# A change to a kernel

A Trainium2 kernel in Tile for eight cores. Each change is traced through the code before it is run; then its result is given, and at the end why.

## The inputs

From the reference program:

~~~python
kernel_name = 'mk_sandwich_d1_jaxref_r8_8caa69'
~~~

The reference program's inputs, by name, type and shape, before any split over the cores:

~~~text
L0_attn_x: bfloat16 [16, 256, 128]
L0_attn_fw_in_w: bfloat16 [512, 128]
L0_attn_fw_conv_w: bfloat16 [256, 1, 4]
L0_attn_fw_conv_b: bfloat16 [256]
L0_attn_fw_xproj_w: bfloat16 [40, 256]
L0_attn_fw_dt_w: bfloat16 [256, 8]
L0_attn_fw_dt_b: bfloat16 [256]
L0_attn_fw_Alog: bfloat16 [256, 16]
L0_attn_fw_Dp: bfloat16 [256]
L0_attn_fw_out_w: bfloat16 [128, 256]
L0_attn_bw_in_w: bfloat16 [512, 128]
L0_attn_bw_conv_w: bfloat16 [256, 1, 4]
L0_attn_bw_conv_b: bfloat16 [256]
L0_attn_bw_xproj_w: bfloat16 [40, 256]
L0_attn_bw_dt_w: bfloat16 [256, 8]
L0_attn_bw_dt_b: bfloat16 [256]
L0_attn_bw_Alog: bfloat16 [256, 16]
L0_attn_bw_Dp: bfloat16 [256]
L0_attn_bw_out_w: bfloat16 [128, 256]
L0_attn_proj_w: bfloat16 [128, 256]
L0_attn_proj_b: bfloat16 [128]
L0_attn_ln_w: bfloat16 [128]
L0_attn_ln_b: bfloat16 [128]
L0_ffn_w1_w: bfloat16 [512, 128]
L0_ffn_w1_s: bfloat16 [512]
L0_ffn_w2_w: bfloat16 [512, 128]
L0_ffn_w2_s: bfloat16 [512]
L0_ffn_h1_w: bfloat16 [512, 512]
L0_ffn_h1_s: bfloat16 [512]
L0_ffn_h2_w: bfloat16 [512, 512]
L0_ffn_h2_s: bfloat16 [512]
L0_ffn_w3_w: bfloat16 [128, 512]
L0_ffn_w3_s: bfloat16 [128]
~~~

## The kernel

This version passes the check below.

~~~python
import numpy as np
import concourse.bass as bass
from concourse import mybir
AF = mybir.ActivationFunctionType
ALU = mybir.AluOpType
BF = mybir.dt.bfloat16
F32 = mybir.dt.float32
EPS = 1e-5
def input_shard_spec():
    return {"L0_attn_x": (("core_a", "core_b", "hbm"), None, None)}
def kernel(tc, ins, outs):
    from contextlib import ExitStack
    with ExitStack() as es:
        es.enter_context(tc.manual_schedule(engines={mybir.EngineType.Activation, mybir.EngineType.DVE, mybir.EngineType.Pool, mybir.EngineType.PE}))
        body(tc, ins, outs, es)
def body(tc, ins, outs, es):
    nc = tc.nc
    out = outs[0]
    V, S, G, T = nc.vector, nc.scalar, nc.gpsimd, nc.tensor
    A = lambda k: ins["L0_attn_" + k]
    W = lambda k: ins["L0_ffn_" + k]
    DIRS = ("fw", "bw")
    cp = es.enter_context(tc.sbuf_pool(name="cst", bufs=1))
    wp = es.enter_context(tc.sbuf_pool(name="wrk", bufs=2))
    pp = es.enter_context(tc.psum_pool(name="ps", bufs=2))
    dp = es.enter_context(tc.tile_pool(name="dr", bufs=1, space=bass.MemoryType.DRAM))
    def ct(shape, dt, name):
        return cp.tile(shape, dt, name=name)
    x = ct([128, 2, 2, 128], BF, "x")
    ident = ct([128, 128], BF, "ident")
    inw, convw, cvec, alog, xpw, dtw, outw = {}, {}, {}, {}, {}, {}, {}
    for d in DIRS:
        inw[d] = ct([128, 4, 128], BF, "inw" + d)
        convw[d] = ct([128, 2, 4], BF, "convw" + d)
        cvec[d] = ct([128, 3, 2], BF, "cvec" + d)
        xpw[d] = ct([40, 256], BF, "xpw" + d)
        dtw[d] = ct([128, 2, 8], BF, "dtw" + d)
        alog[d] = ct([128, 2, 16], BF, "alog" + d)
        outw[d] = ct([128, 256], BF, "outw" + d)
    def ld(eng, dst, src):
        eng.dma_start(out=dst, in_=src)
    def load(d, what, eng=None):
        eng = eng or nc.sync
        if what == "convw":
            ld(eng, convw[d][:], A(d + "_conv_w")[:, :, :].rearrange("(h p) o k -> p h (o k)", p=128))
        elif what == "inw":
            ld(eng, inw[d][:, 0:2], A(d + "_in_w")[0:256, :].rearrange("(b p) i -> p b i", p=128))
        elif what == "inz":
            ld(eng, inw[d][:, 2:4], A(d + "_in_w")[256:512, :].rearrange("(b p) i -> p b i", p=128))
        elif what == "alog":
            ld(eng, alog[d][:], A(d + "_Alog")[:, :].rearrange("(h p) n -> p h n", p=128))
        elif what == "xpw":
            ld(eng, xpw[d][:], A(d + "_xproj_w")[:, :])
        elif what == "dtw":
            ld(eng, dtw[d][:], A(d + "_dt_w")[:, :].rearrange("(h p) r -> p h r", p=128))
        else:
            for j, nm in enumerate(("_conv_b", "_dt_b", "_Dp")):
                ld(eng, cvec[d][:, j, :], A(d + nm)[:].rearrange("(h p) -> p h", p=128))
    spm = tc.manual_schedule(engines={mybir.EngineType.SP})
    spm.__enter__()
    load("fw", "inw", nc.scalar)
    load("fw", "convw")
    ld(nc.sync, x[:, 0], A("x")[0, :, :].rearrange("(p t) d -> p t d", t=2))
    ld(nc.sync, x[:, 1], A("x")[1, :, :].rearrange("(t p) d -> p t d", t=2))
    load("fw", "alog")
    load("fw", "xpw")
    load("fw", "dtw")
    load("fw", "cvec")
    load("bw", "convw")
    load("bw", "inw")
    load("bw", "inz")
    load("fw", "inz")
    load("bw", "xpw")
    load("bw", "dtw")
    load("bw", "cvec")
    load("bw", "alog")
    one = ct([128, 1], F32, "one")
    junk = ct([128, 1], F32, "junk")
    wz = ct([128, 256], F32, "wz")
    mhalf = ct([128, 4], F32, "mhalf")
    ones1 = ct([1, 128], BF, "ones1")
    xT = ct([128, 2, 262], BF, "xT")
    Ebw = ct([128, 4, 128, 16], BF, "Ebw")
    Ed = dp.tile([4, 128, 2048], BF, name="Ed")
    Ed2 = dp.tile([4, 128, 1024], BF, name="Ed2")
    mask = ct([128, 128, 4], BF, "mask")
    NB = 8
    dAt = [ct([128, 2, 4, 256], F32, f"dA{i}") for i in range(4)]
    dA = [dAt[i // 2][:, i % 2] for i in range(NB)]
    V.memset(one[:], 1.0)
    V.memset(wz[:], 0.0)
    V.memset(mhalf[:], -0.5)
    V.memset(xT[:, :, 0:3], 0.0)
    V.memset(xT[:, :, 259:262], 0.0)
    V.memset(ones1[:], 1.0)
    V.memset(Ebw[:, 0], 0.0)
    wzb = wz[:].bitcast(BF)
    S.activation(junk[:], one[:], AF.Exp)
    G.memset(ident[:], 0.0)
    G.affine_select(out=ident[:], in_=ident[:], compare_op=ALU.not_equal, fill=1.0, base=0,
                    pattern=[[-1, 128]], channel_multiplier=1)
    G.tensor_copy(mask[:], ident[:].unsqueeze(2).broadcast_to([128, 128, 4]))
    for a in dA:
        G.memset(a[:, :, 0:1], 0.0)
    def warm(k, n=512, tag="y"):
        for _ in range(k):
            pj = pp.tile([128, 512], F32, name="pj", tag=tag)
            T.matmul(pj[:, :n], lhsT=wzb[:, :128], rhs=wzb[:, :n], start=True, stop=True)
    def rstd_of(mv, k, nm):
        ve = wp.tile([128, k], F32, name="ve", tag="ve")
        V.tensor_scalar_add(ve[:], mv[:, :, 1], EPS)
        rs = wp.tile([128, k], F32, name="rs", tag="rs" + nm)
        G.tensor_tensor(rs[:], ve[:], mhalf[:, :k], ALU.pow)
        return rs
    def stats(srcs, nm):
        k = len(srcs)
        mv = wp.tile([128, k, 2], F32, name="mv", tag="mv" + nm)
        for i, s_ in enumerate(srcs):
            st = wp.tile([128, 6], F32, name="st", tag="st", bufs=4)
            V.bn_stats(st[:], s_)
            V.bn_aggr(mv[:, i, :], st[:])
        return mv, rstd_of(mv, k, nm)
    def tok(s, t):
        return slice(t, 256, 2) if s == 0 else slice(t * 128, (t + 1) * 128)
    dtTs = {}
    cvf, negA, WK, WZ, xpT, WcT, dks = {}, {}, {}, {}, {}, {}, {}
    def prep_a(d):
        na = ct([128, 2, 16], F32, "na" + d)
        S.activation(na[:], alog[d][:], AF.Exp)
        negA[d] = ct([128, 2, 16], F32, "negA" + d)
        G.tensor_scalar(negA[d][:], na[:], -1.0, 0.0, ALU.mult, ALU.add)
    def prep_c(d):
        cvf[d] = ct([128, 3, 2], F32, "cvf" + d)
        G.tensor_copy(cvf[d][:], cvec[d][:])
    def prep_dk(d, h, eng):
        dk = wp.tile([128, 4, 128], BF, name="dk", tag="dk")
        eng.tensor_tensor(dk[:], ident[:].unsqueeze(1).broadcast_to([128, 4, 128]),
                          convw[d][:, h, :].unsqueeze(2).broadcast_to([128, 4, 128]), ALU.mult)
        dks[d, h] = dk
    def prep_w(d, h, evac, tag):
        if d not in WK:
            WK[d] = ct([128, 2, 4, 128], BF, "WK" + d)
        pw = pp.tile([128, 4, 128], F32, name="pw", tag=tag)
        T.matmul(pw[:], lhsT=inw[d][:, h, :], rhs=dks[d, h][:], start=True, stop=True)
        evac(WK[d][:, h], pw[:])
    def prep_x0(d, e1, e2, tag="m"):
        pz = pp.tile([128, 128 + 512], BF, name="pz", tag=tag)
        for h in range(2):
            T.transpose(pz[:8, 128 + h * 128:256 + h * 128], dtw[d][:, h, :], ident[:])
        for h in range(2):
            T.transpose(pz[:, h * 40:h * 40 + 40], xpw[d][:, h * 128:(h + 1) * 128], ident[:40, :40])
        dtT = ct([8, 256], BF, "dtT" + d)
        e1(dtT[:], pz[:8, 128:384])
        xpT[d] = ct([128, 2, 40], BF, "xpT" + d)
        e2(xpT[d][:], pz[:, 0:80].rearrange("p (h c) -> p h c", h=2))
        dtTs[d] = dtT
    def prep_x1(d, tag="m"):
        dtT = dtTs[d]
        pc = pp.tile([128, 2, 256], F32, name="pc", tag=tag)
        for h in range(2):
            T.matmul(pc[:, h, :], lhsT=xpw[d][0:8, h * 128:(h + 1) * 128], rhs=dtT[:], start=True, stop=True)
        WcT[d] = ct([128, 2, 256], BF, "WcT" + d)
        return pc
    def prep_z(d, evac, tag="m"):
        pz = pp.tile([128, 2, 128], BF, name="pzz", tag=tag)
        for h in range(2):
            T.transpose(pz[:, h, :], inw[d][:, 2 + h, :], ident[:])
        WZ[d] = ct([128, 2, 128], BF, "WZ" + d)
        evac(WZ[d][:], pz[:])
    u, zs, delta, Cb, duT = {}, {}, {}, {}, {}
    def conv(d, h, tag):
        pu = pp.tile([128, 2, 256], F32, name="pu", tag=tag)
        for k in range(4):
            o = k if d == "fw" else 6 - k
            T.matmul(pu[:], lhsT=WK[d][:, h, k, :], rhs=xT[:, :, o:o + 256], start=(k == 0), stop=(k == 3))
        return pu
    def usilu(d, h, pu):
        u[d, h] = ct([128, 2, 256], BF, f"u{d}{h}")
        S.activation(u[d, h][:], pu[:], AF.Silu, bias=cvf[d][:, 0, h:h + 1])
    def zproj(d, h, tag):
        pz = pp.tile([128, 2, 256], F32, name="pzp", tag=tag)
        T.matmul(pz[:], lhsT=WZ[d][:, h, :], rhs=xT[:, :, 3:259], start=True, stop=True)
        return pz
    def zsilu(d, h, pz):
        zs[d, h] = ct([128, 2, 256], BF, f"zs{d}{h}")
        S.activation(zs[d, h][:], pz[:], AF.Silu)
    def bproj(d, tag):
        pb = pp.tile([128, 4, 16], F32, name="pb", tag=tag)
        for i in range(4):
            s, t = divmod(i, 2)
            for h in range(2):
                T.matmul(pb[:, i, :], lhsT=u[d, h][:, s, t * 128:(t + 1) * 128], rhs=xpT[d][:, h, 8:24], start=(h == 0), stop=(h == 1))
        bt = ct([128, 4, 16], BF, "bt" + d)
        V.tensor_copy(bt[:], pb[:])
        return bt
    def cproj(d, evac):
        pc = pp.tile([128, 512], F32, name="pC", tag="m")
        for h in range(2):
            T.matmul(pc[:16, :], lhsT=xpT[d][:, h, 24:40], rhs=u[d, h][:], start=(h == 0), stop=(h == 1))
        cs = ct([16, 512], BF, "cs" + d)
        evac(cs[:], pc[:16, :])
        cd = dp.tile([16, 512], BF, name="cd" + d)
        nc.sync.dma_start(out=cd[:], in_=cs[:])
        Cb[d] = ct([128, 16, 512], BF, "Cb" + d)
        return cd
    def cload(d, cd, q):
        nc.sync.dma_start(out=Cb[d][:, q * 4:q * 4 + 4, :], in_=cd[q * 4:q * 4 + 4, :].unsqueeze(0).broadcast_to([128, 4, 512]))
    def ediag(bt):
        ed = Ed[:]
        nc.sync.dma_start(out=bass.AP(ed.tensor, ed.offset, [[2064, 128], [128 * 2048, 4], [1, 16]]), in_=bt[:])
    def dproj(d, h, tag):
        pd = pp.tile([128, 512], F32, name="pd", tag=tag)
        for h2 in range(2):
            T.matmul(pd[:], lhsT=WcT[d][:, h2, h * 128:(h + 1) * 128], rhs=u[d, h2][:], start=(h2 == 0), stop=(h2 == 1))
        return pd
    def dsoft(d, h, pd):
        delta[d, h] = ct([128, 2, 256], F32, f"delta{d}{h}")
        S.activation(delta[d, h][:].rearrange("p s l -> p (s l)"), pd[:], AF.Softplus, bias=cvf[d][:, 1, h:h + 1])
    def du_mul(d, h):
        du = wp.tile([128, 2, 256], BF, name="du", tag="du", bufs=2)
        V.tensor_mul(du[:], delta[d, h][:], u[d, h][:])
        return du
    def du_tr(d, h, du, evac, tag):
        pt = pp.tile([128, 4, 128], BF, name="pt", tag=tag)
        for i in range(4):
            s, t = divmod(i, 2)
            T.transpose(pt[:, i, :], du[:, s, t * 128:(t + 1) * 128], ident[:])
        duT[d, h] = ct([128, 4, 128], BF, f"duT{d}{h}")
        evac(duT[d, h][:], pt[:])
    DpD = {}
    def prep_dp(d):
        DpD[d] = ct([128, 2, 128], BF, "DpD" + d)
        for h in range(2):
            G.tensor_scalar(DpD[d][:, h, :], ident[:], cvf[d][:, 2, h:h + 1], 0.0, ALU.mult, ALU.add)
    def table(f):
        S.activation(junk[:], one[:], f)
    VC, SC = V.tensor_copy, S.copy
    warm(7)
    def ln1_n(s):
        mv, rs = ms[s]
        xns[s] = []
        for t in range(2):
            xn = wp.tile([128, 128], BF, name="xn", tag="xn", bufs=4)
            V.tensor_scalar(xn[:], x[:, s, t, :], mv[:, t, 0:1], rs[:, t:t + 1], ALU.subtract, ALU.mult)
            xns[s].append(xn)
    def ln1_t(s):
        pT = pp.tile([128, 2, 128], BF, name="pT", tag="m")
        for t in range(2):
            T.transpose(pT[:, t, :], xns[s][t][:], ident[:])
        xns[s] = pT
    def ln1_e(s):
        pT = xns[s]
        if s == 0:
            VC(xT[:, s, 3:259].rearrange("i (p t) -> i t p", t=2), pT[:])
        else:
            VC(xT[:, s, 3:259], pT[:].rearrange("i t p -> i (t p)"))
    def conv_s(d, s, h):
        for k in range(4):
            o = k if d == "fw" else 6 - k
            T.matmul(pus[h][:, s, :], lhsT=WK[d][:, h, k, :], rhs=xT[:, s, o:o + 256], start=(k == 0), stop=(k == 3),
                     skip_group_check=True)
    prep_dk("fw", 0, V)
    prep_dk("fw", 1, G)
    ms = [stats([x[:, s, t, :] for t in range(2)], "l1") for s in range(2)]
    prep_w("fw", 0, SC, "dbu")
    prep_w("fw", 1, SC, "dbu")
    prep_a("fw")
    table(AF.Silu)
    prep_c("fw")
    prep_x0("fw", VC, VC)
    pcw = prep_x1("fw")
    SC(WcT["fw"][:], pcw[:])
    xns = {}
    ln1_n(0)
    ln1_t(0)
    ln1_n(1)
    ln1_t(1)
    ln1_e(0)
    ln1_e(1)
    pus = [pp.tile([128, 2, 256], F32, name="pu", tag="dbu") for h in range(2)]
    for h in range(2):
        for sq in range(2):
            conv_s("fw", sq, h)
    for h in range(2):
        usilu("fw", h, pus[h])
    prep_dk("bw", 0, G)
    prep_dk("bw", 1, G)
    prep_c("bw")
    prep_dp("fw")
    prep_w("bw", 0, VC, "y")
    prep_w("bw", 1, VC, "y")
    table(AF.Softplus)
    pd = [dproj("fw", 0, "m")]
    bt = bproj("fw", "y")
    pd.append(dproj("fw", 1, "dbu"))
    for h in range(2):
        dsoft("fw", h, pd[h])
    Efw = wp.tile([128, 4096], BF, name="Efw", tag="ea", bufs=1)[:].rearrange("p (q i l n) -> p q i l n", q=2, i=4, n=4)
    Efw2 = wp.tile([128, 4096], BF, name="Efw2", tag="eb", bufs=1)[:].rearrange("p (i l n) -> p i l n", i=4, n=8)
    def efw(eng, q, a=0, b=4):
        eng.tensor_tensor(Efw[:, q, :, :, a:b], mask[:, :, a:b].unsqueeze(1).broadcast_to([128, 4, 128, b - a]),
                          bt[:, :, q * 4 + a:q * 4 + b].unsqueeze(2).broadcast_to([128, 4, 128, b - a]), ALU.mult)
    for i in range(4):
        nc.sync.dma_start(out=Ed2[i], in_=Ebw[:, 0, :64, :].rearrange("p l n -> p (l n)"))
    cdf = cproj("fw", VC)
    cload("fw", cdf, 0)
    ed2 = Ed2[:]
    nc.sync.dma_start(out=bass.AP(ed2.tensor, ed2.offset, [[1032, 128], [128 * 1024, 4], [1, 8]]), in_=bt[:, :, 8:16])
    cload("fw", cdf, 1)
    nc.sync.dma_start(out=Efw2.rearrange("p i l n -> p i (l n)"), in_=Ed2[:].rearrange("i p c -> p i c"))
    cload("fw", cdf, 2)
    cload("fw", cdf, 3)
    for i in range(4):
        nc.sync.dma_start(out=Ed[i], in_=Ebw[:, 0].rearrange("p l n -> p (l n)"))
    table(AF.Exp)
    efw(G, 1)
    ex = {}
    ex["u0"] = conv("bw", 0, "m")
    du0 = du_mul("fw", 0)
    efw(V, 0)
    du_tr("fw", 0, du0, VC, "y")
    prep_dp("bw")
    for d in DIRS:
        ld(nc.sync, outw[d][:], A(d + "_out_w")[:, :])
    projw = ct([128, 256], BF, "projw")
    ld(nc.sync, projw[:], A("proj_w")[:, :])
    projb = ct([1, 128], BF, "projb")
    ld(nc.sync, projb[:], A("proj_b")[:].unsqueeze(0))
    lnwb = ct([128, 2, 128], BF, "lnwb")
    ld(nc.sync, lnwb[:, 0, :], A("ln_w")[:].unsqueeze(0).broadcast_to([128, 128]))
    ld(nc.sync, lnwb[:, 1, :], A("ln_b")[:].unsqueeze(0).broadcast_to([128, 128]))
    w12 = ct([128, 2, 4, 128], BF, "w12")
    h12 = wp.tile([128, 2, 4, 512], BF, name="h12", tag="big", bufs=1)
    w3 = ct([128, 512], BF, "w3")
    sv = ct([128, 4, 4], BF, "sv")
    s3 = ct([128, 1], BF, "s3")
    for j, nm in enumerate(("w1", "w2")):
        ld(nc.sync, w12[:, j], W(nm + "_w")[:, :].rearrange("(b p) i -> p b i", p=128))
    for j, nm in enumerate(("h1", "h2")):
        ld(nc.sync, h12[:, j], W(nm + "_w")[:, :].rearrange("(b p) i -> p b i", p=128))
    ld(nc.sync, w3[:], W("w3_w")[:, :])
    for j, nm in enumerate(("w1", "w2", "h1", "h2")):
        ld(nc.sync, sv[:, j, :], W(nm + "_s")[:].rearrange("(b p) -> p b", p=128))
    ld(nc.sync, s3[:], W("w3_s")[:].unsqueeze(1))
    spm.__exit__(None, None, None)
    prT = ct([128, 2, 128], BF, "prT")
    prS = ct([128, 128], BF, "prS")
    Wo = {}
    svf = ct([128, 4, 4], F32, "svf")
    w12T = ct([128, 2, 4, 128], BF, "w12T")
    h12T = ct([128, 2, 4, 512], BF, "h12T")
    w3T = ct([128, 4, 128], BF, "w3T")
    def wt(p4, dst, nm):
        p = pp.tile([128, 4, 128], BF, name="p" + nm, tag="m")
        for b, src in enumerate(p4):
            T.transpose(p[:, b, :], src, ident[:])
        S.copy(dst, p[:, :len(p4), :])
    def prep_pr():
        wt([projw[:, i * 128:(i + 1) * 128] for i in range(2)], prT[:], "pr")
        G.tensor_add(prS[:], prT[:, 0, :], prT[:, 1, :])
    def prep_o(i):
        d = DIRS[i]
        pw = pp.tile([128, 2, 128], F32, name="pwo", tag="m")
        for h in range(2):
            T.matmul(pw[:, h, :], lhsT=outw[d][:, h * 128:(h + 1) * 128], rhs=prT[:, i, :], start=True, stop=True)
        Wo[d] = ct([128, 2, 128], BF, "Wo" + d)
        S.copy(Wo[d][:], pw[:])
    def prep_s():
        G.tensor_copy(svf[:], sv[:])
        G.tensor_scalar(svf[:, 0, :], svf[:, 0, :], 0.5, 0.0, ALU.mult, ALU.add)
        G.tensor_tensor(svf[:, 1, :], svf[:, 1, :], svf[:, 0, :], ALU.mult)
        s3f = ct([128, 1], F32, "s3f")
        G.tensor_copy(s3f[:], s3[:])
        G.tensor_scalar(w3[:], w3[:], s3f[:], 0.0, ALU.mult, ALU.add)
        for b in range(4):
            G.tensor_scalar(w12[:, 1, b, :], w12[:, 1, b, :], svf[:, 1, b:b + 1], 0.0, ALU.mult, ALU.add)
    def ffn_w(i):
        if i < 2:
            wt([w12[:, i, b, :] for b in range(4)], w12T[:, i], "w12")
        elif i < 10:
            j, kb = divmod(i - 2, 4)
            wt([h12[:, j, b, kb * 128:(kb + 1) * 128] for b in range(4)], h12T[:, j, kb, :].rearrange("p (b o) -> p b o", b=4), "h12")
        else:
            wt([w3[:, b * 128:(b + 1) * 128] for b in range(4)], w3T[:], "w3")
    yps, yg, pbs, hhs, gs = {}, {}, {}, {}, {}
    chunks = [("fw", 0, h, c) for h in range(2) for c in range(8)] + \
             [("bw", 0, h, c) for h in range(2) for c in range(4)] + \
             [("hf", t, h, c) for t in (1, 0) for h in range(2) for c in range(2)]
    LAST = len(chunks) - 1
    def exps(i):
        d, s, h, c = chunks[i]
        a = dA[i % NB]
        if d == "fw":
            av = a.rearrange("p (s n) l -> p s n l", s=2)
            for n in range(2):
                S.activation(av[:, :, n, 1:256], delta[d, h][:, :, 1:256], AF.Exp, scale=negA[d][:, h, c * 2 + n:c * 2 + n + 1])
        else:
            if chunks[i - NB][0] == "fw":
                G.memset(a[:, :, 255:256], 0.0)
            for n in range(4):
                S.activation(a[:, n, 0:255], delta[d, h][:, s, 0:255], AF.Exp, scale=negA[d][:, h, c * 4 + n:c * 4 + n + 1])
    def pair_view(k):
        return dAt[k][:].rearrange("p u n l -> p u (n l)").rearrange("p u (n l) -> p u n l", l=128)
    def exps_pair(k):
        h, c = divmod(k, 2)
        av = pair_view(k)
        for n in range(8):
            S.activation(av[:, :, n, :], delta["bw", h][:, 1, :].rearrange("p (u l) -> p u l", u=2), AF.Exp,
                         scale=negA["bw"][:, h, c * 8 + n:c * 8 + n + 1])
        G.memset(av[:, 1, :, 127:128], 0.0)
    carry = {}
    def carry_in(k):
        av = pair_view(k)
        cy = wp.tile([128, 8], BF, name="cy", tag="cy", bufs=2)
        G.tensor_tensor(cy[:], av[:, 0, :, 127], hhs[24 + k][:].rearrange("p (n l) -> p n l", l=128)[:, :, 0], ALU.mult)
        G.memset(av[:, 0, :, 127:128], 0.0)
        carry[k] = cy
    def da_of(i):
        if i < 24:
            return dA[i % NB].rearrange("p n l -> p (n l)")
        return dAt[(i - 24) % 4][:, 1 if i < 28 else 0].rearrange("p n l -> p (n l)")
    def dbu(i, fill=True):
        d, s, h, c = chunks[i]
        if d == "fw":
            pb = pp.tile([128, 2, 2, 256], F32, name="pbu", tag="dbu")
            n0 = c * 2
            for s in range(2):
                for t in range(2):
                    e = Efw[:, n0 // 4, s * 2 + t, :, n0 % 4:n0 % 4 + 2] if n0 < 8 else Efw2[:, s * 2 + t, :, n0 - 8:n0 - 6]
                    T.matmul(pb[:, s, :, t * 128:(t + 1) * 128], lhsT=duT[d, h][:, s * 2 + t, :],
                             rhs=e.rearrange("p l n -> p n l"), start=(t == 0), stop=(t == 1), skip_group_check=True)
            pbs[i] = pb[:].rearrange("p s n l -> p (s n l)")
        elif d == "hf":
            pb = pp.tile([128, 8, 128], F32, name="pbu", tag="dbu")
            for n2 in range(2):
                n = c * 8 + n2 * 4
                T.matmul(pb[:, n2 * 4:n2 * 4 + 4, :], lhsT=duT["bw", h][:, 2 + s, :],
                         rhs=Ebw[:, 2 + s, :, n:n + 4].rearrange("p l n -> p n l"), start=True, stop=(s == 1), skip_group_check=True)
                if s == 0:
                    T.matmul(pb[:, n2 * 4:n2 * 4 + 4, 127], lhsT=ident[:], rhs=carry[i - 28][:, n2 * 4:n2 * 4 + 4],
                             start=False, stop=True, skip_group_check=True)
            pbs[i] = pb[:].rearrange("p n l -> p (n l)")
        else:
            pb = pp.tile([128, 4, 256], F32, name="pbu", tag="dbu")
            for n2 in range(2):
                n = c * 4 + n2 * 2
                for t in range(2):
                    T.matmul(pb[:, n2 * 2:n2 * 2 + 2, t * 128:(t + 1) * 128], lhsT=duT[d, h][:, s * 2 + t, :],
                             rhs=Ebw[:, s * 2 + t, :, n:n + 2].rearrange("p l n -> p n l"), start=(t == 0), stop=(t == 1),
                             skip_group_check=True)
            pbs[i] = pb[:].rearrange("p n l -> p (n l)")
    def scan(i, a=0, b=1024):
        d = chunks[i][0]
        if i not in hhs:
            hhs[i] = wp.tile([128, 1024], BF, name="hh", tag="hh", bufs=4)
        hh = hhs[i][:, a:b]
        av, bv = da_of(i)[:, a:b], pbs[i][:, a:b]
        if d == "fw":
            V.tensor_tensor_scan(hh, av, bv, 0.0, ALU.mult, ALU.add)
        else:
            V.tensor_tensor_scan(hh[:, ::-1], av[:, ::-1], bv[:, ::-1], 0.0, ALU.mult, ALU.add)
    def cmul(i, eng=None, n0=0, n1=8):
        eng = eng or G
        d, s, h, c = chunks[i]
        if i not in gs:
            gs[i] = wp.tile([128, 1024], BF, name="g", tag="g", bufs=4)
        g = gs[i][:]
        if d == "fw":
            eng.tensor_tensor(g.rearrange("p (s n l) -> p s n l", s=2, n=2), hhs[i][:].rearrange("p (s n l) -> p s n l", s=2, n=2),
                              Cb[d][:, c * 2:c * 2 + 2, :].rearrange("p n (s l) -> p s n l", s=2), ALU.mult)
        elif d == "bw":
            eng.tensor_tensor(g.rearrange("p (n l) -> p n l", n=4), hhs[i][:].rearrange("p (n l) -> p n l", n=4),
                              Cb[d][:, c * 4:c * 4 + 4, 0:256], ALU.mult)
        else:
            eng.tensor_tensor(g.rearrange("p (n l) -> p n l", n=8)[:, n0:n1, :], hhs[i][:].rearrange("p (n l) -> p n l", n=8)[:, n0:n1, :],
                              Cb["bw"][:, c * 8 + n0:c * 8 + n1, 256 + s * 128:384 + s * 128], ALU.mult)
    def yacc(i, n0=0, n1=8):
        d, s, h, c = chunks[i]
        key = (d, s, h)
        if c == 0 and n0 == 0:
            yp = yps[key] = pp.tile([128, 512], F32, name="yp", tag="y")
            if d == "fw":
                T.matmul(yp[:], lhsT=DpD[d][:, h, :], rhs=u[d, h][:], start=True, stop=False)
            elif d == "bw":
                T.matmul(yp[:, :256], lhsT=DpD[d][:, h, :], rhs=u[d, h][:, s, :], start=True, stop=False)
            else:
                T.matmul(yp[:, :128], lhsT=DpD["bw"][:, h, :], rhs=u["bw", h][:, 1, s * 128:(s + 1) * 128], start=True, stop=False)
        yp = yps[key]
        g = gs[i][:]
        if d == "fw":
            gv = g.rearrange("p (s n l) -> p s n l", s=2, n=2)
            for n in range(2):
                T.matmul(yp[:], lhsT=ident[:], rhs=gv[:, :, n, :], start=False, stop=(c == 7 and n == 1))
        elif d == "bw":
            for n in range(4):
                T.matmul(yp[:, :256], lhsT=ident[:], rhs=g[:, n * 256:(n + 1) * 256], start=False, stop=(c == 3 and n == 3))
        else:
            for n in range(n0, n1):
                T.matmul(yp[:, :128], lhsT=ident[:], rhs=g[:, n * 128:(n + 1) * 128], start=False, stop=(c == 1 and n == 7))
    def ygate(i):
        d, s, h, c = chunks[i]
        if d == "fw" and c == 7:
            yg[d, h] = ct([128, 2, 256], BF, f"yg{d}{h}")
            V.tensor_mul(yg[d, h][:], yps[d, s, h][:].rearrange("p (s l) -> p s l", s=2), zs[d, h][:])
        elif d == "bw" and c == 3:
            yg[d, s, h] = ct([128, 256], BF, f"yg{d}{s}{h}")
            V.tensor_mul(yg[d, s, h][:], yps[d, s, h][:, :256], zs[d, h][:, s, :])
        elif d == "hf" and c == 1:
            if s == 1:
                yg["bw", 1, h] = ct([128, 256], BF, f"ygb1{h}")
            V.tensor_mul(yg["bw", 1, h][:, s * 128:(s + 1) * 128], yps[d, s, h][:, :128], zs["bw", h][:, 1, s * 128:(s + 1) * 128])
    class Post:
        def __init__(self, s, ts, nm, tag):
            self.s, self.ts, self.nm, self.tag = s, ts, nm, tag
            self.k = len(ts)
            self.N = 128 * self.k
        def ps(self, shape, dt, name, tag=None):
            return pp.tile(shape, dt, name=name, tag=tag or self.tag)
        def sb(self, shape, dt, name):
            return wp.tile(shape, dt, name=name, tag=name + self.nm, bufs=1)
        def stats(self, f, nm):
            self.mv, self.rs = stats([f(i) for i in range(self.k)], nm + self.nm)
        def po_a(self, tag=None):
            s = self.s
            self.po = po = self.ps([128, self.k, 128], F32, "po", tag)
            for i, t in enumerate(self.ts):
                T.matmul(po[:, i, :], lhsT=ones1[:], rhs=projb[:], start=(i == 0), stop=False, skip_group_check=True)
                T.matmul(po[:, i, :], lhsT=xT[:, s, 3:259][:, tok(s, t)], rhs=prS[:], start=False, stop=False, skip_group_check=True)
                for h in range(2):
                    T.matmul(po[:, i, :], lhsT=yg["fw", h][:, s, tok(s, t)], rhs=Wo["fw"][:, h, :], start=False, stop=False, skip_group_check=True)
                T.matmul(po[:, i, :], lhsT=yg["bw", s, 0][:, tok(s, t)], rhs=Wo["bw"][:, 0, :], start=False, stop=False, skip_group_check=True)
        def po_b(self):
            s, po = self.s, self.po
            for i, t in enumerate(self.ts):
                T.matmul(po[:, i, :], lhsT=yg["bw", s, 1][:, tok(s, t)], rhs=Wo["bw"][:, 1, :], start=False, stop=(i == self.k - 1), skip_group_check=True)
        def ln_a(self):
            po = self.po
            self.stats(lambda i: po[:, i, :], "p1")
            self.t0 = self.sb([128, self.k, 128], F32, "t0")
            for i in range(self.k):
                V.scalar_tensor_tensor(self.t0[:, i, :], po[:, i, :], self.mv[:, i, 0:1], lnwb[:, 0, :], ALU.subtract, ALU.mult)
        def ln_b(self):
            t1 = self.t1 = self.sb([128, self.k, 128], F32, "t1")
            for i in range(self.k):
                V.scalar_tensor_tensor(t1[:, i, :], self.t0[:, i, :], self.rs[:, i:i + 1], lnwb[:, 1, :], ALU.mult, ALU.add)
            self.stats(lambda i: t1[:, i, :], "p2")
            for i in range(self.k):
                V.tensor_scalar(t1[:, i, :], t1[:, i, :], self.mv[:, i, 0:1], 0.0, ALU.subtract, ALU.add)
        def ln_c(self):
            x2 = self.x2 = self.sb([128, self.k, 128], F32, "x2")
            for i, t in enumerate(self.ts):
                V.scalar_tensor_tensor(x2[:, i, :], self.t1[:, i, :], self.rs[:, i:i + 1], x[:, self.s, t, :], ALU.mult, ALU.add)
            self.stats(lambda i: x2[:, i, :], "p3")
        def ln_d(self, evac):
            pT = self.ps([128, self.N], BF, "pT2")
            for i in range(self.k):
                xn = wp.tile([128, 128], BF, name="xn2", tag="xn", bufs=4)
                V.tensor_scalar(xn[:], self.x2[:, i, :], self.mv[:, i, 0:1], self.rs[:, i:i + 1], ALU.subtract, ALU.mult)
                T.transpose(pT[:, i * 128:(i + 1) * 128], xn[:], ident[:])
            self.xT2 = self.sb([128, self.N], BF, "xn2T")
            evac(self.xT2[:], pT[:])
            if self.s == 0:
                hb = wp.tile([128, 4096], BF, name="hba", tag="ea", bufs=1)[:, :3072]
            else:
                if "hb" not in yg:
                    yg["hb"] = wp.tile([128, 4096], BF, name="hbb", tag="eb", bufs=1)
                hb = yg["hb"][:, self.ts[0] * 2048:self.ts[0] * 2048 + 1536]
            self.hT, self.g0, self.g1 = [hb[:, a * 4 * self.N:(a + 1) * 4 * self.N].rearrange("p (j n) -> p j n", j=4) for a in range(3)]
            self.gl = {}
        def glu_mm(self, j):
            pa = self.ps([128, 2, self.N], F32, "pa")
            for i in range(2):
                T.matmul(pa[:, i, :], lhsT=w12T[:, i, j, :], rhs=self.xT2[:], start=True, stop=True)
            th = wp.tile([128, self.N], F32, name="th", tag="th" + self.nm, bufs=2)
            S.activation(th[:], pa[:, 0, :], AF.Tanh, scale=svf[:, 0, j:j + 1])
            self.gl[j] = pa, th
        def glu_v(self, j):
            pa, th = self.gl[j]
            sa = wp.tile([128, self.N], F32, name="sa", tag="sa" + self.nm, bufs=2)
            V.scalar_tensor_tensor(sa[:], th[:], 1.0, pa[:, 0, :], ALU.add, ALU.mult)
            V.tensor_mul(self.hT[:, j, :], pa[:, 1, :], sa[:])
        def hid(self, l, js):
            cur, nx = (self.hT, self.g0) if l == 0 else (self.g0, self.g1)
            for j in js:
                pg = self.ps([128, self.N], F32, "pg")
                for k in range(4):
                    T.matmul(pg[:], lhsT=h12T[:, l, k, j * 128:(j + 1) * 128], rhs=cur[:, k, :], start=(k == 0), stop=(k == 3))
                S.activation(nx[:, j, :], pg[:], AF.Gelu, scale=svf[:, 2 + l, j:j + 1])
        def fin_a(self):
            self.po = po = self.ps([128, self.k, 128], F32, "po3")
            for i in range(self.k):
                for k in range(4):
                    T.matmul(po[:, i, :], lhsT=self.g1[:, k, i * 128:(i + 1) * 128], rhs=w3T[:, k, :], start=(k == 0), stop=(k == 3))
            self.stats(lambda i: po[:, i, :], "p4")
            self.y = self.sb([128, self.k, 128], F32, "t0")
            for i in range(self.k):
                V.tensor_scalar(self.y[:, i, :], po[:, i, :], self.mv[:, i, 0:1], 0.0, ALU.subtract, ALU.add)
        def fin_b(self):
            self.ob = self.sb([128, self.N], BF, "ob")
            for i in range(self.k):
                V.scalar_tensor_tensor(self.ob[:, i * 128:(i + 1) * 128], self.y[:, i, :], self.rs[:, i:i + 1], self.x2[:, i, :], ALU.mult, ALU.add)
        def gather(self):
            s = self.s
            if "ev" not in yg:
                yg["ev"] = wp.tile([128, 4 * 8 * 128], BF, name="ev", tag="big", bufs=1)
            o = 0 if s == 0 else 2048 + self.ts[0] * 1024
            ev = yg["ev"][:, o:o + 8 * self.N].rearrange("p (r f) -> p r f", r=8)
            with tc.collective(replica_groups=[list(range(8))], shared_outs=[ev], sems=1) as cc:
                (recv,) = cc.sems
                inc = cc.remote_dma_broadcast_einops(ev, self.ob[:], remote_sem=recv, repeat="R p f -> S p R f")
                cc.wait_inc(recv, inc, acquire=[ev])
            if s == 0:
                nc.sync.dma_start(out=out[:, :, :].rearrange("(r s) (p t) d -> s p r (t d)", s=2, t=2)[0], in_=ev)
            else:
                nc.sync.dma_start(out=out[:, :, :].rearrange("(r s) (t p) d -> s t p r d", s=2, t=2)[1, self.ts[0]], in_=ev)
    P0, PU, PL = Post(0, (0, 1), "a", "m"), Post(1, (1,), "b", "m"), Post(1, (0,), "c", "dbu")
    def slot(i):
        if i == 0:
            ex["du"] = du_mul("fw", 1)
            du_tr("fw", 1, ex["du"], SC, "y")
            pcw = prep_x1("bw", "y")
            SC(WcT["bw"][:], pcw[:])
            prep_a("bw")
        elif i == 4:
            ex["z0"] = zproj("fw", 0, "y")
            table(AF.Silu)
            usilu("bw", 0, ex["u0"])
            usilu("bw", 1, ex["u1"])
            zsilu("fw", 0, ex["z0"])
        elif i == 5:
            zsilu("fw", 1, zproj("fw", 1, "m"))
            zsilu("bw", 0, zproj("bw", 0, "m"))
            zsilu("bw", 1, zproj("bw", 1, "y"))
            table(AF.Softplus)
        elif i == 7:
            for h in range(2):
                dsoft("bw", h, dproj("bw", h, "m"))
            table(AF.Exp)
        elif i == 8:
            btb = bproj("bw", "m")
            ediag(btb)
            nc.sync.dma_start(out=Ebw[:].rearrange("p i l n -> p i (l n)"), in_=Ed[:].rearrange("i p c -> p i c"))
        elif i == 9:
            cdb = cproj("bw", SC)
            for q in range(4):
                cload("bw", cdb, q)
        elif i in (10, 11):
            du_tr("bw", i - 10, du_mul("bw", i - 10), SC, "m")
            if i == 11:
                prep_s()
        elif i == 12:
            prep_pr()
        elif i in (13, 14):
            prep_o(i - 13)
        elif 15 <= i <= 24:
            ffn_w(i - 15)
        if i == 25:
            ffn_w(10)
            P0.po_a()
            P0.po_b()
            P0.ln_a()
        elif i == 26:
            P0.ln_b()
        elif i == 27:
            P0.ln_c()
            table(AF.Gelu)
        elif i == 28:
            P0.ln_d(SC)
            P0.glu_mm(0)
            P0.glu_mm(1)
        elif i == 29:
            P0.glu_v(0)
            P0.glu_v(1)
            P0.glu_mm(2)
            P0.glu_mm(3)
        elif i == 30:
            P0.glu_v(2)
            P0.glu_v(3)
            PU.po_a()
            PU.po_b()
            PU.ln_a()
            P0.hid(0, [0, 1])
        elif i == 31:
            PU.ln_b()
            P0.hid(0, [2, 3])
    ne = ny = 0
    upto = {0: 5, 1: 7, 2: 9, 3: 10, 4: 10, 5: 10, 6: 10, 7: 10}
    ne = 0
    for _ in range(3):
        exps(ne)
        ne += 1
    dbu(0)
    ex["u1"] = conv("bw", 1, "m")
    prep_z("fw", SC, "y")
    prep_z("bw", SC, "y")
    prep_x0("bw", SC, SC, "y")
    for i in range(LAST + 1):
        if i < LAST:
            dbu(i + 1)
        if i < LAST:
            scan(i)
        else:
            scan(i, 512, 1024)
            scan(i, 0, 512)
        while ne < min(upto.get(i, i + 5), 24):
            exps(ne)
            ne += 1
        if i in (17, 19, 21, 23):
            exps_pair((i - 17) // 2)
        if 25 <= i <= 28:
            carry_in(i - 25)
        if i < LAST:
            cmul(i)
        lag = 3 if i < 23 else 2
        while ny <= i - lag:
            yacc(ny)
            ygate(ny)
            ny += 1
        slot(i)
    cmul(LAST, G, 4, 8)
    cmul(LAST, V, 0, 4)
    PL.po_a("y")
    yacc(LAST - 1)
    yacc(LAST, 0, 8)
    PU.ln_c()
    ygate(LAST)
    PL.po_b()
    PL.ln_a()
    PU.ln_d(SC)
    PL.ln_b()
    for j in range(4):
        PU.glu_mm(j)
        PU.glu_v(j)
    PL.ln_c()
    P0.hid(1, [0, 1, 2, 3])
    PL.ln_d(VC)
    for j in range(4):
        PL.glu_mm(j)
        PL.glu_v(j)
    PU.hid(0, [0, 1, 2, 3])
    P0.fin_a()
    PL.hid(0, [0, 1, 2, 3])
    P0.fin_b()
    P0.gather()
    PU.hid(1, [0, 1, 2, 3])
    PL.hid(1, [0, 1, 2, 3])
    PU.fin_a()
    PU.fin_b()
    PU.gather()
    PL.fin_a()
    PL.fin_b()
    PL.gather()
~~~

## The check

Each version is built for the chip and then run in the instruction-level simulator with its race detector on. The run must end, and the outputs must be finite and agree with the reference within bounds. A version can fail by a data race, a semaphore race, a deadlock, NaN or inf, wrong values, a read of memory that it has not written, or a refusal by the build. The simulator fills memory that was never written with NaN and refuses most reads of bytes that still belong to an earlier tile. Tile gives a tile its slot at its first write; tiles of one tag take their slots in the order in which the code first writes them, while other ready work may be reordered; a deadlock over slots is found when the kernel is built.

## Change 1, to the kernel above

~~~diff
--- before.py
+++ after.py
@@ -395,8 +395,6 @@
             for n in range(2):
                 S.activation(av[:, :, n, 1:256], delta[d, h][:, :, 1:256], AF.Exp, scale=negA[d][:, h, c * 2 + n:c * 2 + n + 1])
         else:
-            if chunks[i - NB][0] == "fw":
-                G.memset(a[:, :, 255:256], 0.0)
             for n in range(4):
                 S.activation(a[:, n, 0:255], delta[d, h][:, s, 0:255], AF.Exp, scale=negA[d][:, h, c * 4 + n:c * 4 + n + 1])
     def pair_view(k):
@@ -407,7 +405,13 @@
         for n in range(8):
             S.activation(av[:, :, n, :], delta["bw", h][:, 1, :].rearrange("p (u l) -> p u l", u=2), AF.Exp,
                          scale=negA["bw"][:, h, c * 8 + n:c * 8 + n + 1])
-        G.memset(av[:, 1, :, 127:128], 0.0)
+    def resets(i):
+        if i >= 28 or chunks[i][0] == "fw":
+            return
+        if chunks[i][0] == "bw":
+            G.memset(dA[i % NB][:, :, 255:256], 0.0)
+        else:
+            G.memset(pair_view(i - 24)[:, 1, :, 127:128], 0.0)
     carry = {}
     def carry_in(k):
         av = pair_view(k)
@@ -496,7 +500,7 @@
                 T.matmul(yp[:, :256], lhsT=ident[:], rhs=g[:, n * 256:(n + 1) * 256], start=False, stop=(c == 3 and n == 3))
         else:
             for n in range(n0, n1):
-                T.matmul(yp[:, :128], lhsT=ident[:], rhs=g[:, n * 128:(n + 1) * 128], start=False, stop=(c == 1 and n == 7))
+                T.matmul(yp[:, :128], lhsT=ident[:], rhs=g[:, n * 128:(n + 1) * 128], start=False, stop=(c == 1 and n == (3 if n1 == 4 else 7) and not (n0 == 4)))
     def ygate(i):
         d, s, h, c = chunks[i]
         if d == "fw" and c == 7:
@@ -568,7 +572,12 @@
             self.hT, self.g0, self.g1 = [hb[:, a * 4 * self.N:(a + 1) * 4 * self.N].rearrange("p (j n) -> p j n", j=4) for a in range(3)]
             self.gl = {}
         def glu_mm(self, j):
-            pa = self.ps([128, 2, self.N], F32, "pa")
+            if self.N == 128:
+                if j == 0:
+                    self.pa4 = self.ps([128, 4, 2, 128], F32, "pa4", "dbu")
+                pa = self.pa4[:, j]
+            else:
+                pa = self.ps([128, 2, self.N], F32, "pa")
             for i in range(2):
                 T.matmul(pa[:, i, :], lhsT=w12T[:, i, j, :], rhs=self.xT2[:], start=True, stop=True)
             th = wp.tile([128, self.N], F32, name="th", tag="th" + self.nm, bufs=2)
@@ -613,7 +622,7 @@
                 nc.sync.dma_start(out=out[:, :, :].rearrange("(r s) (p t) d -> s p r (t d)", s=2, t=2)[0], in_=ev)
             else:
                 nc.sync.dma_start(out=out[:, :, :].rearrange("(r s) (t p) d -> s t p r d", s=2, t=2)[1, self.ts[0]], in_=ev)
-    P0, PU, PL = Post(0, (0, 1), "a", "m"), Post(1, (1,), "b", "m"), Post(1, (0,), "c", "dbu")
+    P0, PU, PL = Post(0, (0, 1), "a", "m"), Post(1, (1,), "b", "m"), Post(1, (0,), "c", "y")
     def slot(i):
         if i == 0:
             ex["du"] = du_mul("fw", 1)
@@ -652,10 +661,10 @@
             prep_pr()
         elif i in (13, 14):
             prep_o(i - 13)
-        elif 15 <= i <= 24:
-            ffn_w(i - 15)
+        if 23 <= i <= 27:
+            for k in range((i - 23) * 2, min((i - 22) * 2, 11) if i < 27 else 11):
+                ffn_w(k)
         if i == 25:
-            ffn_w(10)
             P0.po_a()
             P0.po_b()
             P0.ln_a()
@@ -673,17 +682,16 @@
             P0.glu_v(1)
             P0.glu_mm(2)
             P0.glu_mm(3)
+            PU.po_a()
+            PU.po_b()
+            PU.ln_a()
         elif i == 30:
             P0.glu_v(2)
             P0.glu_v(3)
-            PU.po_a()
-            PU.po_b()
-            PU.ln_a()
-            P0.hid(0, [0, 1])
+            PU.ln_b()
+            P0.hid(0, [0, 1, 2, 3])
         elif i == 31:
-            PU.ln_b()
-            P0.hid(0, [2, 3])
-    ne = ny = 0
+            PU.ln_c()
     upto = {0: 5, 1: 7, 2: 9, 3: 10, 4: 10, 5: 10, 6: 10, 7: 10}
     ne = 0
     for _ in range(3):
@@ -694,14 +702,22 @@
     prep_z("fw", SC, "y")
     prep_z("bw", SC, "y")
     prep_x0("bw", SC, SC, "y")
+    ny = 0
     for i in range(LAST + 1):
         if i < LAST:
             dbu(i + 1)
+        todo = []
+        while ny <= i - (3 if i < 22 else 2):
+            yacc(ny)
+            todo.append(ny)
+            ny += 1
         if i < LAST:
             scan(i)
         else:
             scan(i, 512, 1024)
+            cmul(i, G, 4, 8)
             scan(i, 0, 512)
+            cmul(i, V, 0, 4)
         while ne < min(upto.get(i, i + 5), 24):
             exps(ne)
             ne += 1
@@ -711,42 +727,45 @@
             carry_in(i - 25)
         if i < LAST:
             cmul(i)
-        lag = 3 if i < 23 else 2
-        while ny <= i - lag:
-            yacc(ny)
-            ygate(ny)
-            ny += 1
+        if i >= 14 and i + 2 < 28:
+            resets(i + 2)
+        for k in todo:
+            ygate(k)
         slot(i)
-    cmul(LAST, G, 4, 8)
-    cmul(LAST, V, 0, 4)
-    PL.po_a("y")
+    PL.po_a("m")
     yacc(LAST - 1)
-    yacc(LAST, 0, 8)
-    PU.ln_c()
+    yacc(LAST, 4, 8)
+    yacc(LAST, 0, 4)
     ygate(LAST)
     PL.po_b()
     PL.ln_a()
+    P0.hid(1, [0, 1])
     PU.ln_d(SC)
     PL.ln_b()
     for j in range(4):
         PU.glu_mm(j)
-        PU.glu_v(j)
+    PU.glu_v(0)
+    PU.glu_v(1)
+    P0.hid(1, [2, 3])
     PL.ln_c()
-    P0.hid(1, [0, 1, 2, 3])
+    PU.glu_v(2)
+    PU.glu_v(3)
     PL.ln_d(VC)
+    PU.hid(0, [0, 1])
     for j in range(4):
         PL.glu_mm(j)
+    P0.fin_a()
+    for j in range(4):
         PL.glu_v(j)
-    PU.hid(0, [0, 1, 2, 3])
-    P0.fin_a()
-    PL.hid(0, [0, 1, 2, 3])
     P0.fin_b()
     P0.gather()
+    PU.hid(0, [2, 3])
+    PL.hid(0, [0, 1, 2, 3])
     PU.hid(1, [0, 1, 2, 3])
-    PL.hid(1, [0, 1, 2, 3])
     PU.fin_a()
     PU.fin_b()
     PU.gather()
+    PL.hid(1, [0, 1, 2, 3])
     PL.fin_a()
     PL.fin_b()
     PL.gather()
~~~

### Trace

1. The diff, in order.
   - `exps` and `exps_pair` lose their `G.memset` of column 255 and column 127. A new `resets(i)` does these memsets on `dA[i % NB]` and `pair_view(i - 24)[:, 1]`, called in loop trip i for chunk i+2 from i = 14.
   - `yacc`: the `stop` condition changes for halves of the last chunk.
   - `glu_mm`: for N = 128 a single `pa4` `[128,4,2,128]` F32 on tag "dbu"; otherwise `pa` as before.
   - `PL` moves from tag "dbu" to "y".
   - `ffn_w` calls move from trips 15..25 to trips 23..27 (tag "m").
   - `slot`: `PU.po_a`, `po_b`, `ln_a` move from trip 30 to the end of trip 29; `PU.ln_b` to 30; `PU.ln_c` to 31; `P0.hid(0)` wholly in 30.
   - Main loop: `yacc` moves before `scan`, `ygate` stays later, lag 2 starts at i = 22, the last `cmul` halves move into the loop, and the `ny` initialisation moves.
   - Tail: order of `PL.po_a("m")`, `yacc(LAST, 4, 8)`, `glu_*`, `hid`, `fin_*` and the gathers.

2. Do the moved memsets arrive before their scans and after the exps? `resets(16)` runs in trip 14 on `dA[0]`, and `exps(16)` ran in trip 12 (`min(12 + 5, 24)` = 17). The activation writes 0:255 and the memset 255:256, so every column is written before `scan(16)` in trip 16. For a middle chunk, `exps(23)` runs in trip 19, `resets(23)` in 21, the scan in 23. For pairs, `exps_pair(0)` runs in trip 17 and `exps_pair(3)` in trip 23; `resets(24)` runs in trip 22 and `resets(27)` in trip 25, before scans 24 and 27. `i + 2 < 28` ends the series at 27, and `carry_in` still zeroes u = 0. Could a memset hit a newer pair? `resets(17)` is trip 15, `exps_pair(0)` trip 17. The order holds, and Tile tracks the accesses of these tiles.

3. Does the `stop` change leave a group open? A full call has n0 = 0, n1 = 8 and stops at n = 7. `yacc(LAST, 4, 8)` has n0 = 4, so no stop; `yacc(LAST, 0, 4)` stops at n = 3 and comes second. `LAST` has c = 1, so neither call makes a new `yp`, and `start=False` throughout adds onto the group opened by chunk 30. All eight blocks of `g` are written: 4..7 by `cmul(i, G, 4, 8)` and 0..3 by `cmul(i, V, 0, 4)`, each after its half of the scan. It closes.

4. `pa4` takes 4·2·128·4 = 4096 bytes, two banks. The tag "dbu" already has `pbu` `[128, 8, 128]` F32, also 4096 bytes, so its slots do not grow. Two values of j share a bank; every matmul there is `start=True, stop=True`, and the Trainium skill's PSUM page says that a first matmul clears bits, not data, so finished neighbours survive. Each matmul output is 128 columns inside one bank. `PU` and `PL` take one slot each, after `scan(30)` and `scan(31)` have freed the two `pbu` tiles.

5. `ffn_w`: trips 23..26 give k = 0,1 / 2,3 / 4,5 / 6,7, and trip 27 gives `range(8, 11)`. All eleven are done before `P0.ln_d` in trip 28 uses `w12T`. Each "m" tile is evacuated by `S.copy` at once, so none stays held.

6. `yacc` before `scan`: tag "y" has two slots. In trip 22, `yacc(19)` finishes the bw h = 0 group, then `yacc(20)` opens the h = 1 group while `ygate(19)` is still ahead on Vector. Is a slot free? The fw h = 1 group was released by `ygate(15)` in trip 18, so two live tiles fit. Later groups open in trips 26, 28 and 30, with the previous gates in 25, 27 and 29. `ygate(23)` in trip 25 precedes `P0.po_b`. No cycle here.

7. Tag "m" in trips 28 to 30: `pp` has `bufs=2`, and "m" sets no other count. `P0` has N = 256, so `glu_mm` takes the `else` branch, `self.ps([128, 2, self.N], F32, "pa")`, on its own tag "m".
   - Trip 28: `pT2`, freed by `evac`; then `pa` for j = 0 and for j = 1 occupy both slots.
   - Trip 29: `P0.glu_v(0)` and `P0.glu_v(1)` read them and free both. `P0.glu_mm(2)` and `P0.glu_mm(3)` first-write two more `pa` tiles, again both slots.
   - Their last readers are in `glu_v(2)` and `glu_v(3)`: `V.scalar_tensor_tensor(sa[:], th[:], 1.0, pa[:, 0, :], ...)` and `V.tensor_mul(self.hT[:, j, :], pa[:, 1, :], sa[:])`. Those calls stand in trip 30.

8. Next in trip 29 comes the added `PU.po_a()`. `PU = Post(1, (1,), "b", "m")`, and `po_a` with no tag uses `self.tag`, so `po` is a third "m" tile. Can its first matmul (`lhsT=ones1[:]`) get a slot? Only after `glu_v(2)` on Vector has read `pa` of j = 2.

9. Can Vector reach `glu_v(2)` first? `PU.ln_a()` follows in trip 29, and its `stats(lambda i: po[:, i, :], "p1")` issues `V.bn_stats(st[:], s_)` on `po`. `kernel` enters `manual_schedule` with DVE and PE among its engines, so Vector keeps the written order: `bn_stats` of `po`, the rest of `ln_a`, then trip 30's `scan(30)`, and only then `glu_v(2)`. So `po` waits for the slot held until `glu_v(2)`, `glu_v(2)` stands behind `bn_stats`, and `bn_stats` waits for `po`. The cycle is closed. In the version before, `P0.glu_v(2)` and `P0.glu_v(3)` stood ahead of `PU.po_a()` in trip 30.

10. Could another slot or order break the cycle? `pa4` would relieve "m" only for N = 128, which `P0` is not. `PL` moving to "y" changes nothing for "m". The tag argument "m" is used for `PL` only after the loop. The evacuating `Tanh` activation reads `pa[:, 0, :]` but is not the last reader. Nothing frees a slot earlier.

11. Tail, briefly: `PL.po_a("m")` and the later "m" and "y" tiles come after the blocked point, so they do not change which fault is met first.

12. Weighing: memsets, `stop`, `pa4`, weights and the "y" rotation close. The fault in steps 7 to 9 depends only on program order and two slots, so it holds on every schedule, and it should be found when the slots are assigned at build. The forecast is a deadlock over the slots of tag "m" in trip 29.

Verdict before the run: it deadlocks (chance of passing: 3 in 100).

### Result

The version deadlocked.

~~~text
concourse.bass_interp.DeadlockException: Deadlock detected!
Tile po_1209 (needed by I-1210, InstMatmult from kernel.py::531) is waiting for a slot of tag 'm' of pool 'ps' (bufs=2); all of that tag's slots are held by pa_1199, pa_1204.
If the tiles on a line above must be live at the same time, raise bufs= for their tag or give some of them another tag.
Core 0, ins I-1211, InstMatmult from kernel.py::532 deadlocked waiting for instruction I-1210, InstMatmult from kernel.py::531 to start in instruction I-1211
Core 0, ins I-1212, InstMatmult from kernel.py::534 deadlocked waiting for instruction I-1211, InstMatmult from kernel.py::532 to start in instruction I-1212
Core 0, ins I-1213, InstMatmult from kernel.py::534 deadlocked waiting for instruction I-1212, InstMatmult from kernel.py::534 to start in instruction I-1213
Core 0, ins I-1214, InstMatmult from kernel.py::535 deadlocked waiting for instruction I-1213, InstMatmult from kernel.py::534 to start in instruction I-1214
Core 0, ins I-1215, InstMatmult from kernel.py::539 deadlocked waiting for instruction I-1214, InstMatmult from kernel.py::535 to start in instruction I-1215
Core 0, ins I-1218, InstBNStats from kernel.py::120 deadlocked waiting for instruction I-1215, InstMatmult from kernel.py::539 to complete in instruction I-1218
Core 0, ins I-1219, InstBNStatsAggregate from kernel.py::121 deadlocked waiting for instruction I-1218, InstBNStats from kernel.py::120 to complete in instruction I-1219
Core 0, ins I-1221, InstTensorScalarPtr from kernel.py::111 deadlocked waiting for instruction I-1219, InstBNStatsAggregate from kernel.py::121 to complete in instruction I-1221
Core 0, ins I-1223, InstTensorTensor from kernel.py::113 deadlocked waiting for instruction I-1221, InstTensorScalarPtr from kernel.py::111 to complete in instruction I-1223
Core 0, ins I-1225, InstTensorScalarPtr from kernel.py::545 deadlocked waitin
~~~

## Trying a fix

Steps 7 to 9 found it: `po_1209` is the tile of `PU.po_a()`, `pa_1199` and `pa_1204` are P0's for j = 2, 3, and I-1218 is the blocking `bn_stats`. PL's `th` slots, freed behind `P0.fin_a()`, repeat the slip through bank-ordered `pa4` matmuls.

~~~diff
--- before.py
+++ after.py
@@ -683,5 +683,5 @@
             P0.glu_mm(2)
             P0.glu_mm(3)
-            PU.po_a()
+            PU.po_a("y")
             PU.po_b()
             PU.ln_a()
@@ -755,7 +755,9 @@
     for j in range(4):
         PL.glu_mm(j)
+    PL.glu_v(0)
+    PL.glu_v(1)
     P0.fin_a()
-    for j in range(4):
-        PL.glu_v(j)
+    PL.glu_v(2)
+    PL.glu_v(3)
     P0.fin_b()
     P0.gather()
~~~

In trip 29 one "y" slot is free since `ygate(25)`, and `ygate(27)` frees the other before `yacc(28)`, so `po` no longer waits for `glu_v(2)`. `PL.glu_v(0)` and `PL.glu_v(1)` now release both `th` buffers before Vector waits for `P0.fin_a`. No pool grows. The remaining risk is another slot or bank cycle in the reordered tail; tracing its Tensor, Scalar and Vector orders found none. Chance of passing: 85 in 100.

The patched version deadlocked.

~~~text
concourse.bass_interp.DeadlockException: Deadlock detected!
Tile th_1388 (needed by I-1389, InstActivation from kernel.py::584) is waiting for a slot of tag 'thb' of pool 'wrk' (bufs=2); all of that tag's slots are held by th_1380, th_1384.
If the tiles on a line above must be live at the same time, raise bufs= for their tag or give some of them another tag.
Core 0, ins I-1390, InstMatmult from kernel.py::582 deadlocked waiting for instruction I-1389, InstActivation from kernel.py::584 to complete in instruction I-1390
Core 0, ins I-1391, InstMatmult from kernel.py::582 deadlocked waiting for instruction I-1389, InstActivation from kernel.py::584 to complete in instruction I-1391
Core 0, ins I-1391, InstMatmult from kernel.py::582 deadlocked waiting for instruction I-1390, InstMatmult from kernel.py::582 to start in instruction I-1391
[cut]
~~~

### A second try, on top of the first

The first fault is gone and one it hid shows. `thb` belongs to PU; `th_1380` and `th_1384` are j = 0 and 1, `th_1388` is j = 2. I-1390 and I-1391 are the j = 3 matmuls behind I-1389; the rest is cut. The change calls all four `PU.glu_mm(j)` before `PU.glu_v(0)`, which releases the first `th`. Its reads of `pa4` likely wait also for the accesses to `pa4` written before them, so for the j = 3 activation, which stands behind the blocked j = 2 one. The first try relied on separate banks there; its reordering for PL could not cure this. Four live `th` tiles must fit. Sharing one four-slot tag between PU and PL keeps the batching and uses the space of their two two-slot tags.

~~~diff
--- before.py
+++ after.py
@@ -581,5 +581,5 @@
             for i in range(2):
                 T.matmul(pa[:, i, :], lhsT=w12T[:, i, j, :], rhs=self.xT2[:], start=True, stop=True)
-            th = wp.tile([128, self.N], F32, name="th", tag="th" + self.nm, bufs=2)
+            th = wp.tile([128, self.N], F32, name="th", tag="th" + str(self.N), bufs=512 // self.N)
             S.activation(th[:], pa[:, 0, :], AF.Tanh, scale=svf[:, 0, j:j + 1])
             self.gl[j] = pa, th
~~~

For N = 128 the tag has four slots, so no `Tanh` waits for its own half's `glu_v`. PL takes them after PU: Scalar reaches PL's activations behind the `Gelu` of `PU.hid(0, [0, 1])`, which needs every `PU.glu_v`. P0 keeps two slots of 1024 bytes. The pool total stays equal: four times 512 bytes replaces twice two. The remaining risk is a further cycle or race in the tail. Chance of passing: 85 in 100.

The patched version passed the check.

The run confirms that both deadlocks are gone; it was not run on a chip. The patch cures them. That reads of `pa4` wait for the j = 3 activation was a guess at left-out lines, and the pass does not prove it. The first try's PL reorder was tested only together with other hunks and may be unneeded with four `th` slots. It gives up placing `P0.fin_a()` before `PL.glu_v(0)` and `PL.glu_v(1)`.

## Why change 1 failed

The deciding rule, from the messages and the code: a tag's slot comes free only after its holder's last use. If that reader is queued behind the waiter, no schedule helps, because Vector, Scalar and Tensor keep the written order under `manual_schedule`.

Before the change, `P0.glu_v(2)` and `P0.glu_v(3)` stood ahead of `PU.po_a()` in trip 30, so both "m" slots were free for `po`.

The second fault is again a wait for slots, in another pool: `th` had two slots for four activations written ahead of the first `glu_v`. The printed lines do not show what held `PU.glu_v(0)`, the last reader of the first `th`, back. That its read of `pa4` waits for the later activations is inferred. Before, each `PU.glu_v(j)` followed its own `PU.glu_mm(j)` with a separate `pa`, so at most two `th` tiles were needed.

The build stops while instructions are being ordered, so no program reaches a chip.

The trace in hindsight. The forecast was right and by the true cause. Steps 7 to 9 decided it.

Step 5 is false in "`P0.ln_d` in trip 28 uses `w12T`": `ln_d` transposes with `ident`, and `w12T` is first read by `P0.glu_mm(0)`, later in trip 28. Its conclusion survives, since `ffn_w` ends in trip 27.

Step 4 counts the banks and slots of `pa4` but not the `th` tiles that the batched activations need. Step 12 therefore says too much when it lets `pa4` close: the first try's run met a deadlock over `thb` there. Step 11 rightly leaves the tail as later than the first fault, but the tail held this second one.

The recounts in steps 2, 4 and 6 hold: `exps(16)` in trip 12, 4096 bytes for `pa4`, `yacc(19)` and `yacc(20)` in trip 22. The failing build does not test them. The patched version keeps those lines and passes.

To carry over. When a call that allocates a tile is moved earlier in a manually ordered kernel, or several such calls are batched, count the live tiles of every tag they use at that point, in SBUF as well as PSUM. Check that the last use of the holder whose slot the new tile needs does not itself wait for the new tile, directly or through the order of an engine.
